# A change to a kernel

A Trainium2 kernel in raw Bass. Each change is traced through the code before it is run; then its result is given, and at the end why.

## The inputs

The reference program's inputs, by name, type and shape:

~~~text
L0_attn_x: float32 [1, 2048, 256]
L0_attn_wq_down: float32 [128, 256]
L0_attn_q_norm_w: float32 [128]
L0_attn_wq_up: float32 [2048, 128]
L0_attn_wq_rope: float32 [1024, 128]
L0_attn_wkv_down: float32 [64, 256]
L0_attn_kv_norm_w: float32 [64]
L0_attn_wkv_up: float32 [4096, 64]
L0_attn_wk_rope: float32 [64, 256]
L0_attn_wo: float32 [256, 2048]
L0_ffn_wq_gate: int32 [704, 256]
L0_ffn_s_gate: float32 [704]
L0_ffn_wq_up: int32 [704, 256]
L0_ffn_s_up: float32 [704]
L0_ffn_wq_down: int32 [256, 704]
L0_ffn_s_down: float32 [256]
L0_c: float32 [1, 256]
L0_wmod: float32 [256, 1536]
~~~

## The kernel

This version passes the check below. Parts that the changes do not touch are left out, as marked.

~~~python
from contextlib import ExitStack
import numpy as np
import concourse.bass as bass
from concourse import mybir
F32 = mybir.dt.float32
F32R = mybir.dt.float32r
BF16 = mybir.dt.bfloat16
I32 = mybir.dt.int32
ALU = mybir.AluOpType
ACT = mybir.ActivationFunctionType
AX = mybir.AxisListType
P = 128
S = 2048
D = 256
DH = D // P
H = 16
PAIRS = H // 2
NOPE, ROPE, VD = 128, 64, 128
QR, KR = 128, 64
HID = 704
HB = 6
TT = S // P
C = 512
NC = S // C
# ... lines 25 to 27 left out
NEG = -1.0e30
SCALE = float(1.0 / np.sqrt(NOPE + ROPE))
# ... lines 30 to 35 left out
def in_place(nc, stack, name, shape, dt, dt_after):
    with nc.sbuf_tensor(f"{name}_first", shape, dt) as first:
        pass
    return first, stack.enter_context(nc.sbuf_tensor(name, shape, dt_after))
def build(nc, x, wq_down, q_norm_w, wq_up, wq_rope, wkv_down, kv_norm_w, wkv_up, wk_rope, wo,
          wq_gate, s_gate, wq_up_ffn, s_up, wq_down_ffn, s_down, cvec, wmod,
          ident_c, masks_c, rope_nat, rope_q, out):
    with ExitStack() as base:
        base.enter_context(nc.allow_non_contiguous_dma(reason="vectors of a few hundred elements laid over the partitions"))
        def sb(stack, name, shape, dt=F32):
            return stack.enter_context(nc.sbuf_tensor(name, shape, dt))
        def sem(name):
            return base.enter_context(nc.semaphore(name))
        ps = base.enter_context(nc.psum_tensor("ps", [P, 8, C], F32))
        wq_d = nc.dram_tensor("wq_scratch", (PAIRS, P, 2 * 2 * P), F32, kind="Internal").ap()
        o_d = nc.dram_tensor("o_scratch", (PAIRS, P, S), F32, kind="Internal").ap()
        l_d = nc.dram_tensor("l_scratch", (H, S), F32, kind="Internal").ap()
        ffn_d = nc.dram_tensor("ffn_scratch", (P, 3, DH * HB * P), F32, kind="Internal").ap()
        r_d = nc.dram_tensor("r_scratch", (H, S), F32, kind="Internal").ap()
        X = sb(base, "X", [P, TT, D])
        ident = sb(base, "ident", [P, P])
        identb = sb(base, "identb", [P, P], BF16)
        masks = sb(base, "masks", [P, 2, P])
        maskb = sb(base, "maskb", [P, 2, P], BF16)
        ones = sb(base, "ones", [P, 64])
        WVO, WVL = in_place(nc, base, "WVO", [P, PAIRS, D], F32, F32R)
# ... lines 62 to 69 left out
        def pair_rows(d, p):
            rows = d[2 * p:2 * p + 2, :] if isinstance(p, int) else d[bass.ds(2 * p, 2), :]
            return rows.rearrange("h (a n) -> (h a) n", n=2 * S // P)
        st = sb(base, "st", [P, TT, 6])
        mv = sb(base, "mv", [P, TT, 2])
        rs = sb(base, "rs", [P, 3, 2 * TT])
        with ExitStack() as early:
            FI, FW = [], []
            for n, name in enumerate(("gate", "up", "down")):
                shape = [P, HB, D] if n < 2 else [P, DH, HB * P]
                whole, same = in_place(nc, early, f"ffn_{name}", shape, I32, F32)
                FI.append(whole)
                FW.append(same)
            FTD = sb(early, "ffn_down_t", [P, HB * D])
        attn_kept = base.enter_context(ExitStack())
        QT = [sb(attn_kept, n, [P, S], F32R) for n in ("qt_hi", "qt_lo")]
        K = [[sb(attn_kept, f"k{v}_{n}", [P, S], F32R) for n in ("hi", "lo")] for v in range(2)]
        KN = sb(attn_kept, "KN", [P, TT, 192])
        with ExitStack() as scratch:
            Z = sb(scratch, "Z", [P, TT, D])
            hT = sb(scratch, "hT", [P, DH, S])
            WU = sb(scratch, "WU", [P, H, QR])
            WKV = sb(scratch, "WKV", [P, 2 * H, KR])
            WR = sb(scratch, "WR", [P, PAIRS, QR])
            WO = sb(scratch, "WO", [P, DH, H * VD])
            WMOD = sb(scratch, "WMOD", [P, DH, 6 * D])
            WD = WVO
            WDT = sb(scratch, "WDT", [P, DH, D])
            ropeN = sb(scratch, "ropeN", [P, 2, TT, ROPE // 2])
            cc = sb(scratch, "cc", [P, 6, DH])
            qnw = sb(scratch, "qnw", [P, 1])
            kvw = sb(scratch, "kvw", [P, 3])
            WQ = sb(scratch, "WQ", [P, PAIRS, 2, 2, P], F32R)
            fsc = sb(scratch, "fsc", [P, 2, HB])
            fsd = sb(scratch, "fsd", [P, 2, DH])
            PJ = Z
            SQ = WU[:, :, :].rearrange("p h r -> p (h r)")[:, 0:TT // 2 * 192].rearrange("p (t c) -> p t c", c=192)
            woT = hT[:, :, :].rearrange("p a (h d) -> p (a h) d", d=D)
            WQf = WMOD[:, :, :].rearrange("p a n -> p (a n)")[:, 0:PAIRS * 2 * P].rearrange("p (g m r) -> p g m r", g=PAIRS, m=2)
# ... lines 109 to 115 stand in the diff
                first_job[name] = len(jobs)
                jobs += readers
            J_WD, J_MOD, J_MOD2, J_ZT, J_ABS, J_ROPE, J_FFN, J_QK, J_WOT, J_WVO = (
                first_job[n] for n in ("WD", "MOD", "MOD2", "ZT", "ABS", "ROPE", "FFN", "QK", "WOT", "WVO"))
            def j_proj(k):
                return first_job["PROJ"] + k if k < TT // 4 else first_job["PROJ2"] + k - TT // 4
            x_landed, c_landed, small_landed, wd_landed, abs_landed = [sem(f"x_landed_{q}") for q in range(4)], sem("c_landed"), sem("small_landed"), sem("wd_landed"), sem("abs_landed")
            wr_landed, ident_landed = sem("wr_landed"), sem("ident_landed")
            masks_landed, rope_landed, wmod_landed, wo_landed = sem("masks_landed"), sem("rope_landed"), [sem("wmod_landed_0"), sem("wmod_landed_1")], sem("wo_landed")
            filled = sem("prep_bank_filled")
            emptied = {"A": sem("prep_emptied_by_scalar"), "V": sem("prep_emptied_by_vector")}
            dve_step, pool_step = sem("prep_vector_step"), sem("prep_pool_step")
            z_ready, silu_exp, var_rec, std_ready = sem("z_ready"), sem("silu_exp"), sem("var_rec"), sem("std_ready")
            silu_ready, mod_ready, rms_rec, rms_root, rms_ready = sem("silu_ready"), sem("mod_ready"), sem("rms_rec"), sem("rms_root"), sem("rms_ready")
            wq_stored, ffn_stored, ffn_down_stored = sem("wq_stored"), sem("ffn_stored"), sem("ffn_down_stored")
            ffn_landed, ffn_scales_landed, ffn_cleared = sem("ffn_landed"), sem("ffn_scales_landed"), sem("ffn_cleared")
            ffn_dequant = sem("ffn_dequantised")
            ones_set, wq_high, wq_low = sem("ones_set"), sem("wq_high"), sem("wq_low")
            q_nat_ready, kv_nat_ready, rope_nat_ready, wo_scaled = [sem("q_nat_ready_0"), sem("q_nat_ready_1")], sem("kv_nat_ready"), sem("rope_nat_ready"), sem("wo_scaled")
            qk_high = sem("qk_high")
            HT = TT // 2
            def emptied_count(job):
                return sum(1 for e in jobs[:job + 1] if e == jobs[job])
            def wait_emptied(e, job):
                e.wait_ge(emptied[jobs[job]], emptied_count(job))
            def by_half(k, hf):
                return rs[:, k, :].rearrange("p (s t) -> p s t", s=2)[:, :, HT * hf:HT * hf + HT]
            with nc.Block() as block:
                @block.sync
                def _(e):
                    xv = x.rearrange("a (t p) d -> p (a t) d", p=P)
                    for q in range(4):
                        e.dma_start(X[:, 4 * q:4 * q + 4, :], xv[:, 4 * q:4 * q + 4, :]).then_inc(x_landed[q], 16)
                    e.dma_start(WU[:, :, :], wq_up.rearrange("(h p) r -> p h r", p=P)).then_inc(abs_landed, 16)
                    e.dma_start(WKV[:, :, :], wkv_up.rearrange("(h p) r -> p h r", p=P)).then_inc(abs_landed, 16)
# ... lines 151 to 163 left out
                    e.wait_ge(wq_high, 1)
                    e.wait_ge(wq_low, 1)
                    e.dma_start(wq_d.rearrange("g p n -> p g n"), WQ[:, :, :, :, :].rearrange("p g a m r -> p g (a m r)").bitcast(F32)).then_inc(wq_stored, 16)
# ... lines 167 to 170 left out
                def _(e):
                    e.dma_start(ident[:, :], ident_c).then_inc(ident_landed, 16)
                    e.memset(kvw[:, :], 1.0).then_inc(ones_set, 1)
                    e.memset(ones[:, :], 1.0)
                    e.memset(fsc[:, :, :], 0.0).then_inc(ffn_cleared, 1)
                    for n in range(2):
                        e.memset(FI[n][:, HB - 1, :], 0).then_inc(ffn_cleared, 1)
                    e.memset(FW[2][:, :, HID:HB * P], 0.0).then_inc(ffn_cleared, 1)
                    e.dma_start(qnw[:, :], q_norm_w.rearrange("(p a) -> p a", a=1)).then_inc(small_landed, 16)
                    e.wait_ge(ones_set, 1)
                    for col, row in ((0, 0), (1, KR), (2, 0), (2, KR)):
                        e.dma_start(kvw[row:row + KR, col:col + 1], kv_norm_w.rearrange("(p a) -> p a", a=1)).then_inc(small_landed, 16)
                    e.dma_start(masks[:, :, :], masks_c.rearrange("k p n -> p k n")).then_inc(masks_landed, 16)
                    e.wait_ge(ffn_cleared, 4)
                    for n, sc in enumerate((s_gate, s_up)):
                        e.dma_start(fsc[:, n, 0:HB - 1], sc[0:(HB - 1) * P].rearrange("(b p) -> p b", p=P)).then_inc(ffn_scales_landed, 16)
                        e.dma_start(fsc[0:HLAST, n, HB - 1:HB], sc[(HB - 1) * P:HID].rearrange("(p b) -> p b", b=1)).then_inc(ffn_scales_landed, 16)
                    e.dma_start(fsd[:, 0, :], s_down.rearrange("(a p) -> p a", p=P)).then_inc(ffn_scales_landed, 16)
                    e.wait_ge(rope_landed, 16)
                    e.wait_ge(filled, J_ROPE + 2)
                    done = 0
                    for hf in range(2):
                        wait_emptied(e, j_proj(4 * hf + 3))
                        ts = slice(HT * hf, HT * hf + HT)
                        kr = PJ[:, ts, 192:256].rearrange("p t (r o) -> p t r o", o=2)
                        kn = KN[:, ts, :].rearrange("p t (m r o) -> p t m r o", m=3, o=2)
                        cosn, sinn = ropeN[:, 0, ts, :], ropeN[:, 1, ts, :]
                        for o, (f0, f1, op) in enumerate(((cosn, sinn, ALU.subtract), (sinn, cosn, ALU.add))):
                            e.tensor_tensor(rope_tmp[:, 0, :, :], kr[:, :, :, 0], f0, ALU.mult).then_inc(pool_step, 1)
                            e.tensor_tensor(rope_tmp[:, 1, :, :], kr[:, :, :, 1], f1, ALU.mult).then_inc(pool_step, 1)
                            done += 2
                            e.wait_ge(pool_step, done)
                            for m in (0, 2):
                                last = e.tensor_tensor(kn[:, :, m, :, o], rope_tmp[:, 0, :, :], rope_tmp[:, 1, :, :], op)
                            last.then_inc(rope_nat_ready, 1)
                            e.wait_ge(rope_nat_ready, 2 * hf + o + 1)
                    e.wait_ge(wq_high, 1)
                    e.tensor_tensor(WQ[:, :, 1, :, :], WQf, WQ[:, :, 0, :, :].bitcast(F32), ALU.subtract).then_inc(wq_low, 1)
                @block.scalar
                def _(e):
                    e.dma_start(cc[:, 0, :], cvec.rearrange("a (k p) -> p (a k)", p=P)).then_inc(c_landed, 16)
                    e.dma_start(WD[:, 0, :], wq_down).then_inc(wd_landed, 16)
                    e.dma_start(WD[0:KR, 1, :], wkv_down).then_inc(wd_landed, 16)
                    e.dma_start(WD[KR:P, 1, :], wk_rope).then_inc(wd_landed, 16)
                    for n, cols in enumerate((slice(0, 2 * D), slice(2 * D, 6 * D))):
                        e.dma_start(WMOD[:, :, cols], wmod[:, cols].rearrange("(a p) n -> p a n", p=P)).then_inc(wmod_landed[n], 16)
                    e.wait_ge(c_landed, 16)
                    e.activation(cc[:, 1, :], cc[:, 0, :], ACT.Exp, scale=-1.0).then_inc(silu_exp, 1)
                    for hf in range(2):
                        ts = slice(HT * hf, HT * hf + HT)
                        e.wait_ge(var_rec, hf + 1)
                        e.activation(rs[:, 1, ts], rs[:, 0, ts], ACT.Sqrt).then_inc(std_ready, 1)
                    e.wait_ge(filled, J_WD + 1)
                    e.activation(WDT[:, :, :], ps[:, J_WD % 8, :].rearrange("p (a n) -> p a n", a=DH), ACT.Copy).then_inc(emptied["A"], 1)
                    e.wait_ge(mod_ready, 1)
                    for k in range(2 * NC):
                        tg, half = k // 2, k % 2
                        e.wait_ge(filled, J_ZT + k + 1)
                        e.activation(hT[:, half, C * tg:C * tg + C], ps[:, (J_ZT + k) % 8, :], ACT.Identity,
                                     bias=modc[:, half:half + 1], scale=scale1[:, half:half + 1]).then_inc(emptied["A"], 1)
                    for k in range(TT // 2):
                        e.wait_ge(filled, j_proj(k) + 1)
                        e.activation(PJ[:, 2 * k:2 * k + 2, :], ps[:, j_proj(k) % 8, :].rearrange("p (t n) -> p t n", t=2),
                                     ACT.Copy).then_inc(emptied["A"], 1)
                    wait_emptied(e, J_ROPE + 1)
                    e.activation(WQ[:, :, 0, :, :], WQf, ACT.Copy).then_inc(wq_high, 1)
                    for k in range(9):
                        e.wait_ge(filled, J_FFN + k + 1)
                        e.activation(FT[k // 3][:, C * (k % 3):C * (k % 3) + C], ps[:, (J_FFN + k) % 8, :], ACT.Copy).then_inc(emptied["A"], 1)
                    for hf in range(2):
                        e.wait_ge(rms_rec, hf + 1)
                        e.activation(by_half(1, hf), by_half(0, hf), ACT.Sqrt).then_inc(rms_root, 1)
                    e.wait_ge(rms_ready, 1)
                    for t in range(HT):
                        e.activation(PJ[:, t, 0:QR], PJ[:, t, 0:QR], ACT.Identity, scale=rs[:, 1, t:t + 1]).then_inc(q_nat_ready[0], 1)
                    e.wait_ge(small_landed, 16 * 5)
                    e.wait_ge(ffn_down_stored, 16)
                    for k in range(3 * NC):
                        tg, kind = k // 3, k % 3
                        hi = (QT if kind == 0 else K[kind - 1])[0][:, C * tg:C * tg + C]
                        e.wait_ge(filled, J_QK + k + 1)
                        if kind == 0:
                            e.activation(hi, ps[:, (J_QK + k) % 8, :], ACT.Copy).then_inc(qk_high, 1)
                        else:
                            e.activation(hi, ps[:, (J_QK + k) % 8, :], ACT.Identity, scale=kvw[:, kind - 1:kind]).then_inc(qk_high, 1)
                    e.wait_ge(ffn_stored, 32)
                    for k in range(0, H // 2, 2):
                        e.wait_ge(filled, J_WOT + k + 1)
                        e.activation(woT[:, 2 * k:2 * k + 2, :], ps[:, (J_WOT + k) % 8, :].rearrange("p (h d) -> p h d", h=2), ACT.Copy).then_inc(emptied["A"], 1)
                    for k in range(1, PAIRS // 2, 2):
                        e.wait_ge(filled, J_WVO + k + 1)
                        e.activation(WVO[:, 2 * k:2 * k + 2, :], ps[:, (J_WVO + k) % 8, :].rearrange("p (g d) -> p g d", g=2),
                                     ACT.Identity, scale=kvw[:, 2:3]).then_inc(emptied["A"], 1)
                @block.vector
                def _(e):
                    steps = [0]
                    def settle(ins):
                        steps[0] += 1
                        ins.then_inc(dve_step, 1)
                        e.wait_ge(dve_step, steps[0])
                    v = nc.vector
                    def measure(hf):
                        for t in range(HT * hf, HT * hf + HT):
                            if t % 4 == 0:
                                e.wait_ge(x_landed[t // 4], 16)
                            last = v.bn_stats(st[:, t, :], X[:, t, :])
                        settle(last)
                        for t in range(HT * hf, HT * hf + HT):
                            last = v.bn_aggr(mv[:, t, :], st[:, t, :])
                        settle(last)
                        ts = slice(HT * hf, HT * hf + HT)
                        settle(v.tensor_scalar(rs[:, 2, ts], mv[:, ts, 1], LN_EPS, None, ALU.add))
                        v.reciprocal(rs[:, 0, ts], rs[:, 2, ts]).then_inc(var_rec, 1)
                    def refine(tmp, root, a):
                        settle(v.tensor_tensor(tmp, root, root, ALU.mult))
                        settle(v.tensor_tensor(tmp, tmp, a, ALU.mult))
                        settle(v.tensor_scalar(tmp, tmp, -0.5, 1.5, ALU.mult, ALU.add))
                        return v.tensor_tensor(root, root, tmp, ALU.mult)
                    def norm(hf):
                        e.wait_ge(std_ready, hf + 1)
                        ts = slice(HT * hf, HT * hf + HT)
                        settle(refine(rs[:, 0, ts], rs[:, 1, ts], rs[:, 2, ts]))
                        for t in range(HT * hf, HT * hf + HT):
                            v.tensor_scalar(Z[:, t, :], X[:, t, :], mv[:, t, 0:1], rs[:, 1, t:t + 1],
                                            ALU.subtract, ALU.mult).then_inc(z_ready, 1)
                    measure(0)
                    e.wait_ge(silu_exp, 1)
                    settle(v.tensor_scalar(cc[:, 2, :], cc[:, 1, :], 1.0, None, ALU.add))
                    settle(v.reciprocal(cc[:, 3, :], cc[:, 2, :]))
                    v.tensor_tensor(cc[:, 4, :], cc[:, 0, :], cc[:, 3, :], ALU.mult).then_inc(silu_ready, 1)
                    norm(0)
                    measure(1)
                    e.wait_ge(filled, J_MOD + 1)
                    v.tensor_copy(modc[:, 0:4], ps[:, J_MOD % 8, 0:4]).then_inc(emptied["V"], 1)
# ... lines 305 to 310 stand in the diff
                    v.tensor_scalar(scale1[:, 2:4], modc[:, 8:10], 1.0, None, ALU.add)
                    for n, k in enumerate((2, 5)):
                        g = modc[:, 2 * k:2 * k + 2]
                        v.tensor_scalar(small[:, 2 * n:2 * n + 2], g, 0.0, 2.0, ALU.is_ge, ALU.mult)
                        last = v.tensor_scalar(small[:, 4 + 2 * n:6 + 2 * n], g, -1.0, None, ALU.mult)
                    settle(last)
                    for n, k in enumerate((2, 5)):
                        g = modc[:, 2 * k:2 * k + 2]
                        v.tensor_scalar(small[:, 8 + 2 * n:10 + 2 * n], small[:, 2 * n:2 * n + 2], -1.0, None, ALU.add)
                        last = v.tensor_tensor(small[:, 12 + 2 * n:14 + 2 * n], g, small[:, 4 + 2 * n:6 + 2 * n], ALU.max)
# ... lines 321 to 342 stand in the diff
                    for a in range(DH):
                        v.tensor_scalar(FW[2][:, a, 0:HID], FI[2][:, a, 0:HID], ZERO_POINT, fsd[:, 1, a:a + 1], ALU.subtract, ALU.mult).then_inc(ffn_dequant, 1)
                    for n in range(2):
                        for b in range(HB):
                            v.tensor_scalar(FW[n][:, b, :], FI[n][:, b, :], ZERO_POINT, fsc[:, n, b:b + 1], ALU.subtract, ALU.mult).then_inc(ffn_dequant, 1)
                    for hf in range(2):
                        wait_emptied(e, j_proj(4 * hf + 3))
                        ts = slice(HT * hf, HT * hf + HT)
                        settle(v.tensor_tensor(SQ, PJ[:, ts, 0:192], PJ[:, ts, 0:192], ALU.mult))
                        v.reduce_sum(rs[:, 0, HT * hf:HT * hf + HT], SQ[:, :, 0:QR], AX.X)
                        settle(v.reduce_sum(rs[:, 0, TT + HT * hf:TT + HT * hf + HT], SQ[:, :, QR:192], AX.X))
                        v.tensor_scalar(by_half(2, hf)[:, 0, :], by_half(0, hf)[:, 0, :], 1.0 / QR, RMS_EPS, ALU.mult, ALU.add)
                        settle(v.tensor_scalar(by_half(2, hf)[:, 1, :], by_half(0, hf)[:, 1, :], 1.0 / KR, RMS_EPS, ALU.mult, ALU.add))
                        v.reciprocal(by_half(0, hf), by_half(2, hf)).then_inc(rms_rec, 1)
                    for hf in range(2):
                        e.wait_ge(rms_root, hf + 1)
                        refine(by_half(0, hf), by_half(1, hf), by_half(2, hf)).then_inc(rms_ready, 1)
                        e.wait_ge(rms_ready, hf + 1)
                        for t in range(HT * hf, HT * hf + HT):
                            v.tensor_scalar(KN[:, t, 64:128], PJ[:, t, QR:192], rs[:, 1, TT + t:TT + t + 1], None,
                                            ALU.mult).then_inc(kv_nat_ready, 1)
                            if hf:
                                v.tensor_scalar(PJ[:, t, 0:QR], PJ[:, t, 0:QR], rs[:, 1, t:t + 1], None, ALU.mult).then_inc(q_nat_ready[1], 1)
                    e.wait_ge(wo_landed, 16)
                    for a in range(DH):
                        v.tensor_scalar(WO[:, a, :], WO[:, a, :], gates[:, a:a + 1], None, ALU.mult).then_inc(wo_scaled, 1)
                    for k in range(3 * NC):
                        e.wait_ge(qk_high, k + 1)
                        tg, kind = k // 3, k % 3
                        hi, lo = (t[:, C * tg:C * tg + C] for t in (QT if kind == 0 else K[kind - 1]))
                        full = ps[:, (J_QK + k) % 8, :]
                        if kind == 0:
                            v.tensor_tensor(lo, full, hi.bitcast(F32), ALU.subtract).then_inc(emptied["V"], 1)
                        else:
                            v.scalar_tensor_tensor(lo, full, kvw[:, kind - 1:kind], hi.bitcast(F32), ALU.mult, ALU.subtract).then_inc(emptied["V"], 1)
                    e.wait_ge(ffn_stored, 32)
                    for k in range(1, H // 2, 2):
                        e.wait_ge(filled, J_WOT + k + 1)
                        v.tensor_copy(woT[:, 2 * k:2 * k + 2, :], ps[:, (J_WOT + k) % 8, :].rearrange("p (h d) -> p h d", h=2)).then_inc(emptied["V"], 1)
                    for k in range(0, PAIRS // 2, 2):
                        e.wait_ge(filled, J_WVO + k + 1)
                        v.tensor_scalar(WVO[:, 2 * k:2 * k + 2, :], ps[:, (J_WVO + k) % 8, :].rearrange("p (g d) -> p g d", g=2),
                                        kvw[:, 2:3], None, ALU.mult).then_inc(emptied["V"], 1)
                @block.tensor
                def _(e):
                    t_ = nc.tensor
                    def bank(job):
                        if job >= 8:
                            wait_emptied(e, job - 8)
                        return ps[:, job % 8, :]
                    def project_tokens(ks):
                        for k in ks:
                            b = bank(j_proj(k))
                            if k % 2 == 0:
                                wait_emptied(e, J_ZT + 2 * (k // 2) + 1)
                            for n in range(2):
                                t = 2 * k + n
                                for a in range(DH):
                                    last = t_.matmul(b[:, D * n:D * n + D], hT[:, a, P * t:P * t + P], WDT[:, a, :], start=(a == 0), stop=(a == DH - 1))
                            last.then_inc(filled, 1)
                    e.wait_ge(ident_landed, 16)
                    e.wait_ge(wd_landed, 48)
                    b = bank(J_WD)
                    for half in range(DH):
                        for w in range(2):
                            last = t_.transpose(b[:, (2 * half + w) * P:(2 * half + w + 1) * P], WD[:, w, half * P:(half + 1) * P], ident[:, :])
                    last.then_inc(filled, 1)
                    def modulation(b, columns):
                        for n in columns:
                            for a in range(DH):
                                last = t_.matmul(b[:, n:n + 1], WMOD[:, a, n * P:(n + 1) * P], cc[:, 4, a:a + 1], start=(a == 0), stop=(a == DH - 1))
                        last.then_inc(filled, 1)
                    e.wait_ge(silu_ready, 1)
                    e.wait_ge(wmod_landed[0], 16)
                    modulation(bank(J_MOD), range(4))
                    for k in range(2 * NC):
                        tg, half = k // 2, k % 2
                        b = bank(J_ZT + k)
                        for n in range(CB):
# ... lines 422 to 429 stand in the diff
                    for k in range(2):
                        b = bank(J_ABS + k)
                        for n in range(8):
                            h = 8 * k + n
                            last = t_.matmul(b[:, 64 * n:64 * n + 64], WU[:, h, :], WKV[:, 2 * h, :], start=True, stop=True)
                        last.then_inc(filled, 1)
                    for k in range(2):
                        b = bank(J_ROPE + k)
# ... lines 438 to 443 stand in the diff
                        bk = bank(J_FFN + k)
                        for m in range(2):
                            for a in range(DH):
                                last = t_.transpose(bk[:, D * m + P * a:D * m + P * a + P], FW[2][:, a, P * (2 * k + m):P * (2 * k + m) + P], ident[:, :])
                        last.then_inc(filled, 1)
                    blocks = [(n, a, b) for n in range(2) for a in range(DH) for b in range(HB)]
                    for k in range(6):
                        bk = bank(J_FFN + 3 + k)
                        for m in range(4):
                            n, a, b = blocks[4 * k + m]
                            e.wait_ge(ffn_dequant, DH + HB * n + b + 1)
                            last = t_.transpose(bk[:, P * m:P * m + P], FW[n][:, b, P * a:P * a + P], ident[:, :])
                        last.then_inc(filled, 1)
                    for k in range(3 * NC):
                        tg, kind = k // 3, k % 3
                        b = bank(J_QK + k)
                        for n in range(CB):
                            t = CB * tg + n
                            if kind == 0:
                                e.wait_ge(q_nat_ready[t // HT], t % HT + 1)
                            else:
                                e.wait_ge(kv_nat_ready, t + 1)
                                e.wait_ge(rope_nat_ready, 2 * (t // HT) + 2)
                            src = (PJ[:, t, 0:QR], KN[:, t, 64:192], KN[:, t, 0:128])[kind]
                            last = t_.transpose(b[:, P * n:P * n + P], src, ident[:, :])
                        last.then_inc(filled, 1)
                    e.wait_ge(wo_scaled, DH)
                    for k in range(H // 2):
                        b = bank(J_WOT + k)
                        for n in range(2):
                            for a in range(DH):
                                last = t_.transpose(b[:, D * n + P * a:D * n + P * a + P], WO[:, a, (2 * k + n) * VD:(2 * k + n + 1) * VD], ident[:, :])
                        last.then_inc(filled, 1)
                    wait_emptied(e, J_WOT + H // 2 - 1)
                    wait_emptied(e, J_WOT + H // 2 - 2)
                    for k in range(PAIRS // 2):
                        b = bank(J_WVO + k)
# ... lines 481 to 484 left out
                        last.then_inc(filled, 1)
        with ExitStack() as work:
# ... lines 487 to 573 left out
            def run_pairs(e, prologue, body):
                prologue()
                body(0, False)
                with e.Fori(1, PAIRS - 1) as p:
                    body(p, False)
                body(PAIRS - 1, True)
            with nc.Block() as block:
                @block.sync
                def _(e):
                    def stage(p):
                        src = wq_d[p, :, :] if isinstance(p, int) else wq_d[bass.ds(p, 1), :, :].rearrange("g p n -> p (g n)")
                        e.dma_start(WS[:, :, :, :].rearrange("p a m r -> p (a m r)").bitcast(F32), src).then_inc(weights_staged, 16)
# ... lines 586 to 630 left out
                    e.wait_ge(inverses_stored, 16 * (PAIRS - 1))
                @block.tensor
                def _(e):
                    t_ = nc.tensor
                    def project(c, m, done, bank=MISC):
                        for k, (w, q) in enumerate(((0, 0), (0, 1), (1, 0))):
                            last = t_.matmul(ps[:, bank, :], WS[:, w, m, :], QT[q][:, C * c:C * c + C], start=(k == 0), stop=(k == 2))
                        last.then_inc(done, 1)
                    def spread_maxima(c, hd, g):
                        e.wait_ge(max_split, 2 * (g + 1))
                        for b in range(CB):
                            for part in range(2):
                                col = mhl[:, part, hd * CB + b:hd * CB + b + 1]
                                last = t_.matmul(ps[:, MISC, P * b:P * b + P], col.to_broadcast([P, P]), identb[:, :],
# ... lines 645 to 664 left out
                    def max_pieces(p, w, last_pair):
                        for k in range(2):
# ... lines 667 to 675 left out
                            if diag:
                                last = t_.matmul(ps[:, N0 + k, width - P:width], identb[:, :], maskb[:, 0, :], start=False, stop=True)
                            last.then_inc(piece_ready, 1)
                    def scores(p, u, last_pair):
# ... lines 680 to 688 left out
                        for hd in range(2):
# ... lines 690 to 693 left out
                            if masked:
                                last = t_.matmul(ps[:, b, x0:x0 + P], identb[:, :], maskb[:, 1, :], start=False, stop=True)
# ... lines 696 to 750 left out
                def _(e):
                    v = nc.vector
                    def turn(part, c, g):
                        if part == "cos":
                            e.wait_ge(rope_copied, g + 1)
                            wait(e, q_full, 2 * g)
                            v.tensor_tensor(RC[:, :], RF[:, :], ropeT[:, 0, C * c:C * c + C], ALU.mult).then_inc(rope_mul, 1)
                        elif part == "sin":
                            e.wait_ge(rope_swapped, 32 * (g + 1))
                            v.tensor_tensor(RS[:, :], RS[:, :], ropeT[:, 1, C * c:C * c + C], ALU.mult).then_inc(rope_mul, 1)
# ... lines 761 to 774 left out
                    def split_maxima(pieces_done, c, g):
# ... lines 776 to 781 left out
                        v.tensor_tensor(mhl[:, 1, :], mrow[:, :], mhl[:, 0, :], ALU.subtract).then_inc(max_split, 1)
                    def shift(p, u, last_pair):
# ... lines 784 to 793 left out
                        v.tensor_tensor(PT[:, u % 4, :, x0:C], ps[:, b:b + 2, x0:C], MB[:, MB_SLOT[c], :, x0:C], ALU.subtract).then_inc(shifted, 1)
# ... lines 795 to 820 left out
                def _(e):
                    def copy_abs(g, bank=MISC):
                        e.wait_ge(q_abs, g + 1)
                        wait(e, q_low, g)
                        e.activation(Qf[0:64, 0, :], ps[0:64, bank, :], ACT.Copy).then_inc(q_abs_copied, 1)
                        e.activation(Qf[64:128, 1, :], ps[64:128, bank, :], ACT.Copy).then_inc(q_abs_copied, 1)
                    def copy_rope(g, bank=MISC):
                        e.wait_ge(q_rope, g + 1)
                        wait(e, q_full, 2 * g)
                        e.activation(RF[:, :], ps[:, bank, :], ACT.Copy).then_inc(rope_copied, 1)
                    def high_part(c, g):
                        e.wait_ge(q_abs_copied, 2 * (g + 1))
                        e.wait_ge(q_full, 2 * (g + 1))
                        e.activation(QH[:, c, :, :], Qf[:, :, :], ACT.Copy).then_inc(q_high, 1)
                    def copy_shift(c, hd, g):
                        e.wait_ge(max_spread, 2 * g + hd + 1)
                        e.activation(MB[:, MB_SLOT[c], hd, :], ps[:, MISC, :], ACT.Copy).then_inc(shift_ready, 1)
                    def wait_stored(p, c):
                        wait(e, results_stored[(c + 2) % NC], 32 * (p + c // 2))
                    def copy_sums(p, c):
# ... lines 841 to 843 left out
                        e.activation(Lsb[:, c % 2, :], ps[0:64, MISC, :], ACT.Copy).then_inc(sums_copied, 1)
                    def copy_output(p, c):
# ... lines 846 to 848 left out
                        e.activation(Osb[:, c % 2, :], ps[:, O_BANK, :], ACT.Copy).then_inc(out_copied, 1)
# ... lines 850 to 890 left out
                def _(e):
                    def low_part(c, g):
                        e.wait_ge(q_high, g + 1)
                        e.tensor_tensor(QL[:, c, :, :], Qf[:, :, :], QH[:, c, :, :].bitcast(F32), ALU.subtract).then_inc(q_low, 1)
                    def sum_probs(p, u, last_pair):
# ... lines 896 to 902 left out
                        if j == 0:
                            wait(e, sums_ready, job(p + d, c) - 1)
                            e.tensor_tensor(a, pt, ones[:, 0:1].unsqueeze(2).to_broadcast([P, 2, C]), ALU.mult).then_inc(probs_summed, 1)
# ... lines 906 to 920 left out
        project_and_feed(nc, sb, sem, ps, X, ident, modc, scale1, st, mv, rs, WVO, WVL, LP, results_stored, pair_rows,
                         o_d, l_d, r_d, ffn_d, out)
def project_and_feed(nc, sb, sem, ps, X, ident, modc, scale1, st, mv, rs, WVO, WVL, LP, results_stored, pair_rows,
                     o_d, l_d, r_d, ffn_d, out):
    G = 2
    with ExitStack() as work:
        def full_then_low(name, shape):
            return in_place(nc, work, name, shape, F32, F32R)
        WVH = sb(work, "wvo_hi", [P, PAIRS, D], F32R)
# ... lines 930 to 939 left out
        OF, OL = full_then_low("out_lo", [P, 2, PAIRS, C])
        OH = sb(work, "out_hi", [P, 2, PAIRS, C], F32R)
        RB = sb(work, "RB", [P, PAIRS, C])
# ... lines 943 to 951 left out
        outputs_landed = [[sem(f"outputs_landed_{k}_{g}") for g in range(PAIRS // G)] for k in range(2)]
        inverses_landed = [sem(f"inverses_landed_{g}") for g in range(PAIRS // G)]
# ... lines 954 to 956 left out
        NG = PAIRS // G
        with nc.Block() as block:
            @block.sync
            def _(e):
# ... lines 961 to 965 left out
                def load_inverses(c, g):
                    if c:
                        e.wait_ge(normalised, NG * (c - 1) + g + 1)
                    for o in range(2):
                        src = r_d.rearrange("(g o) s -> o g s", o=2)[o, G * g:G * g + G, C * c:C * c + C].partition_broadcast(64)
                        e.dma_start(RB[64 * o:64 * o + 64, G * g:G * g + G, :], src).then_inc(inverses_landed[g], 16)
                for k in results_stored:
                    e.wait_ge(k, 32 * PAIRS)
                e.dma_start(LP[:, 0, :], pair_rows(l_d, PAIRS - 1)).then_inc(last_sums_landed, 16)
# ... lines 975 to 979 left out
                e.dma_start(pair_rows(r_d, PAIRS - 1), LP[:, 1, :]).then_inc(last_stored, 16)
# ... lines 981 to 997 left out
            def _(e):
                def low_outputs(c, g):
                    part = slice(G * g, G * g + G)
                    e.wait_ge(out_high, NG * c + g + 1)
                    e.tensor_tensor(OL[:, c % 2, part, :], OF[:, c % 2, part, :], OH[:, c % 2, part, :].bitcast(F32),
                                    ALU.subtract).then_inc(out_low, 1)
# ... lines 1004 to 1006 left out
                for c in range(NC):
                    e.wait_ge(h_high, c + 1)
                    e.tensor_tensor(hL[:, :, :], hF[:, :, :], hH[:, :, :].bitcast(F32), ALU.subtract).then_inc(h_low, 1)
# ... lines 1010 to 1013 left out
            def _(e):
# ... lines 1015 to 1017 left out
                def high_outputs(c, g):
# ... lines 1019 to 1022 left out
                    e.activation(OH[:, c % 2, part, :], OF[:, c % 2, part, :], ACT.Copy).then_inc(out_high, 1)
                def high_act(c, hb):
                    e.wait_ge(act_ready, HB * c + hb + 1)
                    e.activation(AH[:, hb, :], AF[:, hb, :], ACT.Copy).then_inc(act_high, 1)
                e.activation(WVH[:, :, :], WVO[:, :, :], ACT.Copy).then_inc(wvo_high, 1)
# ... lines 1028 to 1033 left out
                e.activation(WTH[:, :, :, :], WTF[:, :, :, :], ACT.Copy).then_inc(w_high, 1)
                e.activation(WDH[:, :, :], WDF[:, :, :], ACT.Copy).then_inc(w_high, 1)
                for c in range(NC):
# ... lines 1037 to 1041 left out
                    e.activation(hH[:, :, :], hF[:, :, :], ACT.Copy).then_inc(h_high, 1)
# ... lines 1043 to 1057 left out
            def _(e):
# ... lines 1059 to 1064 left out
                def normalise(c, g):
# ... lines 1066 to 1069 left out
                    v.tensor_tensor(ot, ot, RB[:, part, :], ALU.mult).then_inc(normalised, 1)
# ... lines 1071 to 1085 left out
                def norm_tokens(c):
                    b, r, a = (rs[:, k, CB * c:CB * c + CB] for k in range(3))
                    e.wait_ge(f_root, c + 1)
                    settle(v.tensor_tensor(b, r, r, ALU.mult))
                    settle(v.tensor_tensor(b, b, a, ALU.mult))
                    settle(v.tensor_scalar(b, b, -0.5, 1.5, ALU.mult, ALU.add))
                    settle(v.tensor_tensor(r, r, b, ALU.mult))
                    if c >= 2:
                        e.wait_ge(h_filled, DH * (c - 1))
                    for n in range(CB):
                        t = CB * c + n
                        last = v.tensor_scalar(Z[:, c % 2, n, :], X[:, t, :], mv[:, t, 0:1], rs[:, 1, t:t + 1], ALU.subtract, ALU.mult)
                    last.then_inc(f_z, 1)
                def low_act(c, hb):
                    e.wait_ge(act_high, HB * c + hb + 1)
                    v.tensor_tensor(AL[:, hb, :], AF[:, hb, :], AH[:, hb, :].bitcast(F32), ALU.subtract).then_inc(act_low, 1)
# ... lines 1102 to 1104 left out
                v.tensor_tensor(WVL[:, :, :], WVO[:, :, :], WVH[:, :, :].bitcast(F32), ALU.subtract).then_inc(wvo_low, 1)
# ... lines 1106 to 1111 left out
                v.tensor_tensor(WTL[:, :, :, :], WTF[:, :, :, :], WTH[:, :, :, :].bitcast(F32), ALU.subtract).then_inc(w_low, 1)
                e.wait_ge(w_high, 2)
                v.tensor_tensor(WDL[:, :, :], WDF[:, :, :], WDH[:, :, :].bitcast(F32), ALU.subtract).then_inc(w_low, 1)
                for c in range(NC):
                    if c + 1 < NC:
                        add_and_measure(c + 1)
                    for hb in range(HB):
# ... lines 1119 to 1121 left out
                        v.tensor_tensor(AF[:, hb, :], ps[:, 3 + 2 * (hb % 2), :], SG[:, hb % 2, :], ALU.mult).then_inc(act_ready, 1)
# ... lines 1123 to 1134 left out
            def _(e):
                t_ = nc.tensor
                def project(c, halves=range(2)):
                    for k in halves:
# ... lines 1139 to 1142 left out
                        for m in range(2):
                            b = 2 * k + m
                            for g in range(PAIRS):
# ... lines 1146 to 1148 left out
                                for n, (o, w) in enumerate(((OH, WVH), (OH, WVL), (OL, WVH))):
                                    last = t_.matmul(ps[:, 6 + k, D * m:D * m + D], o[:, c % 2, g, cols], w[:, g, :],
                                                     start=(g == 0 and n == 0), stop=(g == PAIRS - 1 and n == 2))
                        last.then_inc(projected, 1)
                def transpose_tokens(c):
# ... lines 1154 to 1156 left out
                    for a in range(DH):
                        for n in range(CB):
                            last = t_.transpose(ps[:, a, P * n:P * n + P], Z[:, c % 2, n, P * a:P * a + P], ident[:, :])
# ... lines 1160 to 1202 left out
def shape_constants():
    inv = np.float32(1.0) / np.power(np.float32(10000.0), np.arange(0, ROPE, 2, dtype=np.float32) / np.float32(ROPE))
# ... lines 1205 to 1207 left out
    masks = np.stack([np.where(row[None, :] > row[:, None], NEG, 0.0), np.where(row[:, None] > row[None, :], NEG, 0.0)]).astype(np.float32)
    cosq = np.repeat(cos.T, 2, axis=0)
    sinq = np.repeat(sin.T, 2, axis=0) * np.tile([-1.0, 1.0], ROPE // 2)[:, None]
    rope_q = np.stack([np.concatenate([cosq, cosq]), np.concatenate([sinq, sinq])]).astype(np.float32)
    return {"ident": np.eye(P, dtype=np.float32), "masks": masks, "rope_nat": np.stack([cos, sin]), "rope_q": rope_q}
# ... lines 1213 to 1227 left out
~~~

## The check

Each version is built for the chip and then run in the instruction-level simulator with its race detector on. The run must end, and the outputs must be finite and agree with the reference within bounds. A version can fail by a data race, a semaphore race, a deadlock, NaN or inf, wrong values, a read of memory that it has not written, or a refusal by the build. The simulator fills memory that was never written with NaN and refuses most reads of bytes that still belong to an earlier tile.

## Change 1, to the kernel above

~~~diff
--- before.py
+++ after.py
@@ -109,7 +109,7 @@
             FTh = hT[:, :, :].rearrange("p a b -> p (a b)")
             FT = [FTD[:, :], FTh[:, 0:DH * HB * P], FTh[:, DH * HB * P:2 * DH * HB * P]]
             rope_tmp = WR[:, :, :].rearrange("p g r -> p (g r)")[:, 0:TT * ROPE // 2].rearrange("p (k t r) -> p k t r", k=2, r=ROPE // 2)
-            groups = (("WD", "A"), ("MOD", "V"), ("ZT", "A" * (2 * NC)), ("MOD2", "V"), ("PROJ", "A" * (TT // 4)), ("ABS", "VV"), ("ROPE", "VV"),
+            groups = (("WD", "A"), ("MOD", "V"), ("ZT", "A" * (2 * NC)), ("PROJ", "A" * (TT // 4)), ("ABS", "VV"), ("ROPE", "VV"), ("MOD2", "V"),
                       ("PROJ2", "A" * (TT // 4)), ("FFN", "A" * 9), ("QK", "V" * (3 * NC)), ("WOT", "AV" * (H // 4)), ("WVO", "VA" * (PAIRS // 4)))
             jobs, first_job = "", {}
             for name, readers in groups:
@@ -305,6 +305,22 @@
                     e.wait_ge(emptied["V"], emptied_count(J_MOD))
                     v.tensor_scalar(scale1[:, 0:2], modc[:, 2:4], 1.0, None, ALU.add).then_inc(mod_ready, 1)
                     norm(1)
+                    e.wait_ge(ident_landed, 16)
+                    e.wait_ge(masks_landed, 16)
+                    v.tensor_copy(identb[:, :], ident[:, :])
+                    v.tensor_copy(maskb[:, :, :], masks[:, :, :])
+                    e.wait_ge(small_landed, 16 * 5)
+                    for k in range(2):
+                        e.wait_ge(filled, J_ABS + k + 1)
+                        v.tensor_scalar(WQf[:, 4 * k:4 * k + 4, 0, :], ps[:, (J_ABS + k) % 8, :].rearrange("p (g r) -> p g r", g=4),
+                                        qnw[:, 0:1], None, ALU.mult).then_inc(emptied["V"], 1)
+                    for k in range(2):
+                        e.wait_ge(filled, J_ROPE + k + 1)
+                        src = ps[:, (J_ROPE + k) % 8, :].rearrange("p (g a t) -> p g a t", g=4, a=2)
+                        dst = WQf[:, 4 * k:4 * k + 4, 1, :].rearrange("p g (a t) -> p g a t", a=2)
+                        for a in range(2):
+                            last = v.tensor_scalar(dst[:, :, a, :], src[:, :, 1 - a, :], qnw[:, 0:1], None, ALU.mult)
+                        last.then_inc(emptied["V"], 1)
                     e.wait_ge(filled, J_MOD2 + 1)
                     v.tensor_copy(modc[:, 4:12], ps[:, J_MOD2 % 8, 4:12]).then_inc(emptied["V"], 1)
                     e.wait_ge(emptied["V"], emptied_count(J_MOD2))
@@ -321,22 +337,6 @@
                     settle(last)
                     settle(v.tensor_scalar(small[:, 16:20], small[:, 12:16], 0.25, None, ALU.max))
                     settle(v.tensor_tensor(gates[:, :], small[:, 16:20], small[:, 8:12], ALU.mult))
-                    e.wait_ge(ident_landed, 16)
-                    e.wait_ge(masks_landed, 16)
-                    v.tensor_copy(identb[:, :], ident[:, :])
-                    v.tensor_copy(maskb[:, :, :], masks[:, :, :])
-                    e.wait_ge(small_landed, 16 * 5)
-                    for k in range(2):
-                        e.wait_ge(filled, J_ABS + k + 1)
-                        v.tensor_scalar(WQf[:, 4 * k:4 * k + 4, 0, :], ps[:, (J_ABS + k) % 8, :].rearrange("p (g r) -> p g r", g=4),
-                                        qnw[:, 0:1], None, ALU.mult).then_inc(emptied["V"], 1)
-                    for k in range(2):
-                        e.wait_ge(filled, J_ROPE + k + 1)
-                        src = ps[:, (J_ROPE + k) % 8, :].rearrange("p (g a t) -> p g a t", g=4, a=2)
-                        dst = WQf[:, 4 * k:4 * k + 4, 1, :].rearrange("p g (a t) -> p g a t", a=2)
-                        for a in range(2):
-                            last = v.tensor_scalar(dst[:, :, a, :], src[:, :, 1 - a, :], qnw[:, 0:1], None, ALU.mult)
-                        last.then_inc(emptied["V"], 1)
                     e.wait_ge(ffn_scales_landed, 16 * 5)
                     e.wait_ge(ffn_landed, 16 * 5)
                     settle(v.tensor_tensor(fsd[:, 1, :], fsd[:, 0, :], gates[:, 2:4], ALU.mult))
@@ -422,8 +422,6 @@
                             e.wait_ge(z_ready, CB * tg + n + 1)
                             last = t_.transpose(b[:, P * n:P * n + P], Z[:, CB * tg + n, half * P:half * P + P], ident[:, :])
                         last.then_inc(filled, 1)
-                    e.wait_ge(wmod_landed[1], 16)
-                    modulation(bank(J_MOD2), range(4, 12))
                     project_tokens(range(TT // 4))
                     e.wait_ge(abs_landed, 32)
                     e.wait_ge(wr_landed, 16)
@@ -438,6 +436,8 @@
                         for n in range(4):
                             last = t_.transpose(b[:, P * n:P * n + P], WR[:, 4 * k + n, :], ident[:, :])
                         last.then_inc(filled, 1)
+                    e.wait_ge(wmod_landed[1], 16)
+                    modulation(bank(J_MOD2), range(4, 12))
                     project_tokens(range(TT // 4, TT // 2))
                     e.wait_ge(ffn_dequant, DH)
                     for k in range(3):
~~~

### Trace

1. Hunks in order.
 - `groups`: MOD2 moves from before PROJ to after ROPE. All J_ constants derive from it, and with them the banks (`job % 8`) and the `emptied` counts.
 - Vector, first part: `identb`/`maskb` copies, the ABS evacuation and the ROPE evacuation (both into `WQf`) now precede the `filled >= J_MOD2 + 1` wait.
 - Vector, second part: the same block is removed after `gates`.
 - Tensor, first part: the `wmod_landed[1]` wait and `modulation(bank(J_MOD2), range(4, 12))` are removed before `project_tokens(range(TT // 4))`.
 - Tensor, second part: they are added after the ROPE transposes.

2. Job numbers with NC=4, TT=16: WD 0, MOD 1, ZT 2–9, PROJ 10–13, ABS 14–15, ROPE 16–17, MOD2 18, PROJ2 19–22, FFN 23–31, QK from 32. Does the tensor queue fill in that order? It issues WD, MOD, ZT, PROJ, ABS, ROPE, MOD2, PROJ2, FFN, so `filled` reaches 19 at MOD2. Readers using `filled >= job + 1` name the right fill. The numbering agrees.

3. Vector counts: MOD gives `emptied["V"]` 1, ABS 2 and 3, ROPE 4 and 5, MOD2 6. The vector code now evacuates MOD, ABS, ROPE, MOD2 in that order, and `emptied_count(J_MOD2)` is 6. Scalar's `wait_emptied(e, J_ROPE + 1)` wants 5, which is met by the second ROPE evacuation. These counts match.

4. Is there a cycle? MOD2 in bank 18 % 8 = 2 waits for job 10, PROJ k=0, emptied by scalar: `emptied["A"]` count is WD 1 + ZT 8 + 1 = 10. Scalar reaches that after `filled >= 11`, needing nothing from MOD2. PROJ2 k=4 (job 19) waits for job 11, likewise scalar. FFN job 23 waits for job 15, V count 3, and job 26 waits for job 18, V count 6; vector gives both before needing FFN. The wait `ffn_dequant >= DH` follows MOD2 on the tensor queue, and vector's dequantisation needs `gates`, hence MOD2. No cycle appears among the printed lines.

5. What bytes does `WQf` own? The line is `WQf = WMOD[:, :, :].rearrange("p a n -> p (a n)")[:, 0:PAIRS * 2 * P]`, so it is the first 2048 fp32 elements of each partition of `WMOD`. One `a` row of `WMOD` is 6 * 256 = 1536 elements. The view covers all of a=0 and columns 0–511 of a=1.

6. What does MOD2 read? `WMOD[:, a, n * P:(n + 1) * P]` for n = 4..11, which is columns 512–1535 of both a. The a=0 part lies wholly inside `WQf`.

7. Run the ABS writes. k=0 writes `WQf[:, 0:4, 0, :]`, at flat offsets g*256: 0–127, 256–383, 512–639, 768–895. The third is n=4, a=0 and the fourth n=6, a=0. k=1 adds 1024–1151 (n=8) and 1280–1407 (n=10), then 1536–1663 and 1792–1919, which are a=1 columns that only MOD read. ROPE's m=1 writes cover the odd n, 5 to 11. Every a=0 operand of MOD2 is thus a target.

8. What orders the write against the read? Vector's ABS k=0 write waits for `filled >= 15` and `small_landed`; neither implies MOD2. On the tensor queue MOD2 waits for `wmod_landed[1]` and `emptied["A"] >= 10`; the preceding banks 14–17 wait for jobs 6–9, all scalar ones. No vector increment from ABS or ROPE is waited for between. In the old order the writes sat after `e.wait_ge(filled, J_MOD2 + 1)`; the moved block left that wait behind. Nothing orders the vector write with the tensor read, since engines synchronise only by semaphores, as the Trainium skill's "Trainium Architecture — The Big Picture" states.

9. The load is a second conflict. The scalar-issued DMA writes `WMOD[:, :, 512:1536]` and signals `wmod_landed[1]`; only the tensor engine waits for it, now after ROPE. Vector's ABS writes at offset 512 have no wait reaching that DMA's completion, so write against write is unordered too.

10. Remaining places. `identb` and `maskb` keep their landed waits, and `qnw` keeps `small_landed >= 80`. Pool's `rope_tmp` over `WR` still waits `filled >= J_ROPE + 2`, after both WR transposes. The MOD1 reads of columns 0–511 finish before `filled >= 2`, well ahead of the ABS writes.

11. Weighing: counts and banks hold, no deadlock is seen. The fault is the aliasing of `WQf` onto `WMOD`: vector writes unordered against both the second `wmod` load and MOD2's weight reads. The race exists on every schedule because no semaphore chain exists. Overwritten weights would also spoil the modulation values, but that shows only in the later output comparison. The forecast is a data race.

Verdict before the run: it fails with a data race (chance of passing: 3 in 100).

### Result

The version failed with a data race.

~~~text
RaceCondition: Single-core race (core 0)
WRITE(WMOD) without proper synchronization with prior op WRITE(WMOD) that updates wmod_landed_1 to 16, but this WRITE only waited on wmod_landed_1 >= 0. The prior op is SDMA packets on HWDGE queue of Activation (qActDynamicHW) engines 0,1,2,3,4,5,6,7,8,9,10,11,12,13,14,15 (#5 on engine 0).
Prior Instruction I-137 : ACT DMACopy out=[dt.float32@WMOD_set+512:[[3072, 128], [1536, 2], [1, 1024]]] in=[dt.float32@in_L0_wmod_dram_set+512:[[1536, 128], [196608, 2], [1, 1024]]] queue=qActDynamicHW mode=Copy oob_is_err=True cce_op=AluOpType.bypass single_packet=False ant_dge_precooked=True  update:S[wmod_landed_1]+=16
Current Instruction I-349 : DVE TensorScalarPtr wait:S[prep_bank_filled]>=15 out=[dt.float32@WMOD_set:[[3072, 128], [256, 4], [1, 128]]] in=[dt.float32@ps_set+3072:[[4096, 128], [1, 512]], dt.float32@qnw_set:[[1, 128], [1, 1]]] op0=AluOpType.mult reverse0=False op1=AluOpType.bypass reverse1=False apply_transpose=False is_tensor_scalar_addr=False is_scalar_tensor_tensor=False is_tensor_tensor_scan=False negate_second_output=False  update:S[prep_emptied_by_vector]++1
~~~

## Trying a fix

Step 9 found this fault: I-137 is the second `WMOD` load, I-349 the first ABS write into `WQf`; its `prep_bank_filled` wait of 15 stops short of MOD2's fill, 19. Step 8's race with MOD2's reads shares the cure: waiting for 19 before any `WQf` write.

~~~diff
--- before.py
+++ after.py
@@ -311,4 +311,5 @@
                     v.tensor_copy(maskb[:, :, :], masks[:, :, :])
                     e.wait_ge(small_landed, 16 * 5)
+                    e.wait_ge(filled, J_MOD2 + 1)
                     for k in range(2):
                         e.wait_ge(filled, J_ABS + k + 1)
@@ -322,5 +323,4 @@
                             last = v.tensor_scalar(dst[:, :, a, :], src[:, :, 1 - a, :], qnw[:, 0:1], None, ALU.mult)
                         last.then_inc(emptied["V"], 1)
-                    e.wait_ge(filled, J_MOD2 + 1)
                     v.tensor_copy(modc[:, 4:12], ps[:, J_MOD2 % 8, 4:12]).then_inc(emptied["V"], 1)
                     e.wait_ge(emptied["V"], emptied_count(J_MOD2))
~~~

Fill 19 follows tensor's `wmod_landed[1]` wait and MOD2's last weight read, so both conflicts are ordered. The new risk is a deadlock, but jobs 14 to 18 wait only for jobs 6 to 10, all emptied by scalar, and `norm(1)` comes earlier. PROJ2 needs ABS emptied only after MOD2. Job order, banks and the evacuation order of the change stay. A hidden fault in left-out lines is the remaining doubt. Chance of passing: 93 in 100.

The patched version passed the check.

The run confirms that the added order clears the reported race and that holding vector until fill 19 makes no deadlock; no chip ran it. The patch cures the fault. It rules out any overlap of the ABS and ROPE evacuations with the second `wmod` load or MOD2, and the aliasing forbids that overlap anyway, since each of the four evacuations writes columns that MOD2 reads. MOD2 could instead be filled between PROJ and ABS, since `filled >= J_ABS + 1` would then imply it (not run). Then `groups` must match, and vector must also empty MOD2 before ABS, or the `emptied["V"]` counts would name the wrong evacuations.

## Why change 1 failed

Engines synchronise only through semaphores: the Trainium skill says so in "Trainium Architecture — The Big Picture", and "DMA: Bandwidth & Descriptors" makes the full 16 the sign that data landed. In the passing kernel tensor waited for `wmod_landed[1]`, and vector waited `e.wait_ge(filled, J_MOD2 + 1)` before writing `WQf`. A chip would be harmed (not run): MOD2 can read absorbed query weights as modulation weights, or a late load can overwrite `WQf`.

The trace in hindsight. The forecast was right by the real cause. Step 9 names the reported pair, and steps 5 to 7 supply the overlap. Step 8's conflict, the write against MOD2's reads, is real in the code though not the one reported; the patched version lacks both. Steps 2 to 4 hold on a recount of jobs, banks and `emptied` counts. The patched version, with the same job order and one wait moved earlier, supports step 4's finding of no cycle. Step 9's "only the tensor engine waits for it" could not be read from the printed lines alone, since the load that signals `wr_landed`, which tensor awaits before ABS, is left out; the message confirms that the write had no wait on `wmod_landed[1]`.

To carry over. When a block moves ahead of a wait, check every buffer it writes for a view over another tensor, and whether that wait was what ordered the tensor's loads and last reads before the write.
